# A change to a kernel

A Trainium2 kernel in raw Bass. Each change is traced through the code before it is run; then its result is given, and at the end why.

## The inputs

From the reference program:

~~~python
kernel_name = 'mk_xattn_seq_d2_seqx_r4_44d6f7'
~~~

The reference program's inputs, by name, type and shape:

~~~text
x: float32 [2, 512, 320]
ctx_768: float32 [2, 1024, 192]
L0_xattn_Wq: float32 [320, 320]
L0_xattn_Wk: float32 [192, 320]
L0_xattn_Wv: float32 [192, 320]
L0_xattn_Wq_ca: float32 [4, 320]
L0_xattn_Wk_ca: float32 [192, 320]
L0_xattn_Wv_ca: float32 [192, 320]
L0_xattn_Wout: float32 [320, 320]
L0_xattn_b_out: float32 [320]
L1_xattn_n1_g: float32 [320]
L1_xattn_n1_b: float32 [320]
L1_xattn_q1: float32 [320, 320]
L1_xattn_k1: float32 [320, 320]
L1_xattn_v1: float32 [320, 320]
L1_xattn_o1_w: float32 [320, 320]
L1_xattn_o1_b: float32 [320]
L1_xattn_n2_g: float32 [320]
L1_xattn_n2_b: float32 [320]
L1_xattn_q2: float32 [320, 320]
L1_xattn_k2: float32 [192, 320]
L1_xattn_v2: float32 [192, 320]
L1_xattn_o2_w: float32 [320, 320]
L1_xattn_o2_b: float32 [320]
L1_xattn_n3_g: float32 [320]
L1_xattn_n3_b: float32 [320]
L1_xattn_ff_w1: float32 [320, 2560]
L1_xattn_ff_b1: float32 [2560]
L1_xattn_ff_w2: float32 [1280, 320]
L1_xattn_ff_b2: float32 [320]
~~~

## The kernel

This version passes the check below. Parts that the changes do not touch are left out, as marked.

~~~python
import numpy as np
import concourse.bass as bass
from concourse import mybir
F32 = mybir.dt.float32
F32R = mybir.dt.float32r
ALU = mybir.AluOpType
ACT = mybir.ActivationFunctionType
AX = mybir.AxisListType
B, SQ, D = 2, 512, 320
SK, DC = 1024, 192
TOK = B * SQ
TT = TOK // 128
FTILES = [(0, 128), (128, 128), (256, 64)]
KF = len(FTILES)
CT, CP = 2, 96
NCA = 4
UQ = DC
H0, D0 = 8, 40
H1, D1 = 20, 16
FF = 4 * D
FT = FF // 128
EPS = 1e-5
RING = 4
PRING = 4
SLOTS = 4
SBANKS = (4, 5, 6)
W0, W1 = D0 + 2, D1 + 1
V0, V1 = H0 * W0 + 64 - W0, H1 * W1 + 32 - W1
OBANK = 7
# ... lines 30 to 51 left out
    def base(self, j):
        return 64 * (j % self.stack)
    def column(self, j, q):
        return (j % self.stack * self.inner + j // self.stack) * self.nqt + q
A_MAIN = Attention("main", H0, D0, 64, 1, SQ, 128, SK - NCA, 13)
A_CA = Attention("ca", H0, D0, 64, 1, UQ, 96, SQ, 10)
A_SELF = Attention("self", H1, D1, 32, 2, SQ, 128, SQ, 8)
A_CROSS = Attention("cross", H1, D1, 32, 2, SQ, 128, SK, 12)
class Group:
    def __init__(self, a, n, number):
        self.a, self.n, self.number = a, n, number
        self.turn = number % SLOTS
# ... lines 64 to 85 left out
    def pairs_to(self, i):
        return self.first_pair[i] + self.groups[i].a.kt * self.groups[i].a.pairs
    def chunks_at(self, s):
        reach = [s0 + self.groups[i].a.lead for s0, (i, t) in enumerate(self.steps[:s + 1])]
        before = max([self.lead - 1] + reach[:-1])
        return range(before + 1, max(before, reach[-1]) + 1)
    def chunk(self, c):
        if c < len(self.steps):
            i, t = self.steps[c]
            a = self.groups[i].a
            ended = i - 1 if t == 0 and i > 0 else None
            return ended, [(i, m) for m in range(t * a.per_step, (t + 1) * a.per_step)]
        return (len(self.groups) - 1 if c == len(self.steps) else None), []
S_FIRST = Stream("first", (A_MAIN, A_CA), 0)
S_SELF = Stream("self", (A_SELF,), 16)
S_CROSS = Stream("cross", (A_CROSS,), 26)
def build(nc, ins, out_dram):
    at = [16512]
    def place(name, shape, dt=F32, offset=None):
        size = int(np.prod(shape[1:])) * 4
        if offset is None:
            offset = at[0]
            at[0] += -(-size // 32) * 32
        return nc.alloc_sbuf_tensor_at(name, shape, dt, offset=offset)
    def region(size):
        start = at[0]
        at[0] += size
        return start
# ... lines 114 to 181 left out
    PS = nc.alloc_psum_tensor("PS", [128, 8, 512], F32)
    def dram(name, shape):
        return nc.dram_tensor(name, shape, F32, kind="Internal").ap()
# ... lines 185 to 189 left out
    def sem(name):
        count[0] += 1
        return nc.alloc_semaphore(name)
# ... lines 193 to 202 left out
    ALL_A, ALL_C, ALL_B = 16 * len(loads["a"]), 16 * len(loads["c"]), 16 * (len(loads["b"]) + 1)
    def rows_of(dst, b, m, c, n):
        f0, fn = FTILES[m]
        return dst[:, b * D + f0:b * D + f0 + fn, c:c + n].rearrange("t f n -> f t n")
    def feat_job(w, parts, ktiles, src, m, b, c, n, dst):
        f0, fn = FTILES[m]
        return dict(kind="s", mm=[(w[0:p, k, f0:f0 + fn], src(k, p)) for k, p in zip(range(ktiles), parts)],
                    m=fn, n=n, src=None, dst=rows_of(dst, b, m, c, n))
    XP = [128, 128, 64]
    CPS = [CP, CP]
    def x_cols(b):
        return lambda k, p: act_t[0:p, k, b * SQ:(b + 1) * SQ]
    def c_cols(b, c):
        return lambda k, p: ctx_t[0:p, k, b * SK + c:b * SK + c + 512]
    def v_job(mm, layer, dst, tile):
        return dict(kind="v", mm=mm, layer=layer, src=None, dst=dst[:, tile, :])
    C_FROM = 2 * B * KF
# ... lines 220 to 234 left out
    def second_jobs():
        jobs = []
        for b in range(B):
            for c in (0, 512):
                jobs += [feat_job(w_k2, CPS, CT, c_cols(b, c), m, b, c, 512, k2_d) for m in range(KF)]
            for t in range(8):
                jobs.append(v_job([(ctx_t[0:CP, k, b * SK + t * 128:b * SK + t * 128 + 128], w_v2[0:CP, k, :])
                                   for k in range(CT)], 1, v2c, b * 8 + t))
        return jobs
    def self_jobs():
        jobs = []
        for b in range(B):
            for m in range(KF):
                jobs.append(feat_job(w_s0, XP, KF, x_cols(b), m, b, 0, SQ, q1_d))
                jobs.append(feat_job(w_s1, XP, KF, x_cols(b), m, b, 0, SQ, k1_d))
        return jobs
    def self_value_jobs():
        jobs = []
        for b in range(B):
            for t in range(4):
                jobs.append(v_job([(act_t[0:p, k, (b * 4 + t) * 128:(b * 4 + t + 1) * 128], w_s2[0:p, k, :])
                                   for k, p in enumerate(XP)], 1, v1c, b * 4 + t))
        return jobs
    def cross_jobs():
        return [feat_job(w_s0, XP, KF, x_cols(b), m, b, 0, SQ, q2_d) for b in range(B) for m in range(KF)]
    class Projection:
        def __init__(self, name, jobs, banks=(0, 1, 2, 3), vbanks=(4, 5)):
# ... lines 262 to 278 left out
            self.padded = sem(name + "_padded") if nv else None
            if not ns:
                return
            self.high = sem(name + "_high")
            self.low = sem(name + "_low")
            self.stored = [sem(f"{name}_stored{s}") for s in range(RING)]
        def wait_stored(self, eng):
            for s in range(RING):
                n = len(range(s, self.ns, RING))
                if n:
                    eng.wait_ge(self.stored[s], 16 * n)
# ... lines 290 to 294 left out
    def share(ph, x, of):
        n = len(ph.jobs)
        return ph.jobs[x * n // of:(x + 1) * n // of]
    def split_bank(ph, j):
        return PS[0:j["m"], ph.banks[j["i"] % len(ph.banks)], 0:j["n"]]
    def value_bank(ph, j):
        return PS[:, ph.vbanks[j["i"] % 2], 0:D]
    def inputs_in(eng, ph, j):
        if ph is first and j["at"] == C_FROM:
            eng.wait_ge(loaded_c, ALL_C)
    def pe_projection(pe, ph, jobs=None):
        nb = len(ph.banks)
        for j in ph.jobs if jobs is None else jobs:
            inputs_in(pe, ph, j)
            if not j["mm"]:
                continue
            if j["kind"] == "s":
# ... lines 312 to 321 left out
    def heads_of(v, heads, w):
        return v[:, 0:heads * w].rearrange("p (h w) -> p h w", w=w)
# ... lines 324 to 343 left out
    def dve_projection(dve, ph, jobs=None):
        for j in ph.jobs if jobs is None else jobs:
            if j["kind"] == "s":
                i = j["i"]
                dve.wait_ge(ph.high, i + 1)
                nc.vector.tensor_tensor(split[0:j["m"], i % RING, 1, 0:j["n"]],
                                        split_bank(ph, j) if j["mm"] else j["src"],
                                        split[0:j["m"], i % RING, 0, 0:j["n"]].bitcast(F32),
                                        ALU.subtract).then_inc(ph.low, 1)
    def sp_projection(sp, ph, jobs=None):
        for j in ph.jobs if jobs is None else jobs:
            i = j["i"]
            if j["kind"] == "s":
                sp.wait_ge(ph.low, i + 1)
                sp.dma_start(j["dst"], split[0:j["m"], i % RING, :, 0:j["n"]].bitcast(F32)).then_inc(
                    ph.stored[i % RING], 16)
# ... lines 360 to 376 left out
    m_loaded = [sem(f"m_loaded{s}") for s in range(SLOTS)]
    first_ones, stack_ones, v1_set = sem("first_ones"), sem("stack_ones"), sem("v1_set")
    brought, m_brought = [0] * (2 * SLOTS), [0] * SLOTS
    for st in (S_FIRST, S_SELF, S_CROSS):
        for g in st.groups:
            if g.a is A_CA:
                g.place = g.n
                g.q_t = q_sl[g.n // 2][:, 512 * (g.n % 2):512 * (g.n % 2) + 512]
                g.k_t = k_sl[g.n // 2][:, 1024 * (g.n % 2):1024 * (g.n % 2) + 1024]
            else:
                s = g.number % SLOTS
                g.place = 2 * s
                g.q_t, g.k_t = q_sl[s][:, :], k_sl[s][:, :]
            brought[g.place] += 16 * 4 * g.a.stack
            m_brought[g.turn] += 16 * 2 * g.a.stack
            g.loads, g.m_loads = brought[g.place], m_brought[g.turn]
    def q_view(g):
        a = g.a
        return g.q_t[:, 0:a.inner * a.nq].rearrange("p (i n) -> p i n", i=a.inner)
    def k_view(g):
        a = g.a
        return g.k_t[:, 0:a.inner * a.row].rearrange("p (i n) -> p i n", i=a.inner)
    def sp_load_q(sp, g):
        a = g.a
        for e in range(a.stack):
            r0 = (g.n * a.stack + e) * a.d * a.inner
            both = a.qd[:, r0:r0 + a.d * a.inner, :].rearrange("s (d i) n -> s d (i n)", i=a.inner)
            f, w = a.base(e), a.inner * a.nq
            sp.dma_start(g.q_t[f:f + 2 * a.d, 0:w].bitcast(F32),
                         both[0].unsqueeze(1).to_broadcast([a.d, 2, w])).then_inc(q_loaded[g.place], 16)
            sp.dma_start(g.q_t[f + 2 * a.d:f + 3 * a.d, 0:w].bitcast(F32), both[1]).then_inc(q_loaded[g.place], 16)
    def sp_load_k(sp, g):
        a = g.a
        for e in range(a.stack):
            r0 = (g.n * a.stack + e) * a.d * a.inner
            both = a.kd[:, r0:r0 + a.d * a.inner, :].rearrange("s (d i) n -> s d (i n)", i=a.inner)
            f, w = a.base(e), a.inner * a.row
            sp.dma_start(g.k_t[f:f + 2 * a.d, 0:w].bitcast(F32),
                         both.rearrange("s d n -> d s n")).then_inc(q_loaded[g.place], 16)
            sp.dma_start(g.k_t[f + 2 * a.d:f + 3 * a.d, 0:w].bitcast(F32), both[0]).then_inc(q_loaded[g.place], 16)
    def sp_load_m(sp, st, i):
        g = st.groups[i]
        a = g.a
        sp.wait_ge(st.score_free, 3 + st.flip_use[i] + 1)
        cols = a.cols // a.stack
        for e in range(a.stack):
            for part in range(2):
                f = a.base(e) + a.rows + part
                sp.dma_start(g.q_t[f:f + 1, 0:cols * a.qt].bitcast(F32).rearrange("o (c n) -> o c n", n=a.qt),
                             msplit[e * cols:(e + 1) * cols, g.turn, part, 0:a.qt].bitcast(F32)).then_inc(
                    m_loaded[g.turn], 16)
    def sp_load(sp, st, i):
        sp_load_k(sp, st.groups[i])
        sp_load_q(sp, st.groups[i])
    def sp_first(sp):
        st = S_FIRST
        first.wait_stored(sp)
        sp.wait_ge(first_ones, 1)
        for i in range(SLOTS):
            sp_load(sp, st, i)
        for x in range(A_MAIN.kt + 1):
            sp_projection(sp, second, share(second, x, st.lead))
        sp_load_m(sp, st, 0)
        for x in range(A_MAIN.kt + 1, st.lead):
            sp_projection(sp, second, share(second, x, st.lead))
        nm = A_MAIN.groups
        for i in range(nm):
            sp_load_m(sp, st, i + 1)
            if i == nm - 1:
                sp_load_m(sp, st, nm + 1)
            sp.wait_ge(st.pair, st.pairs_to(i))
            if i + SLOTS < nm:
                sp_load(sp, st, i + SLOTS)
            else:
                c = nm + 2 * (i + SLOTS - nm)
                sp_load(sp, st, c)
                sp_load(sp, st, c + 1)
        for i in range(nm + 2, len(st.groups)):
            sp_load_m(sp, st, i)
    def sp_self(sp):
        st = S_SELF
        selfp.wait_stored(sp)
        sp.wait_ge(stack_ones, 1)
        for i in range(SLOTS - 1):
            sp_load(sp, st, i)
        sp_load_m(sp, st, 0)
        sp_load(sp, st, SLOTS - 1)
        for i in range(len(st.groups) - 1):
            sp_load_m(sp, st, i + 1)
            if i + SLOTS < len(st.groups):
                sp.wait_ge(st.pair, st.pairs_to(i))
                sp_load(sp, st, i + SLOTS)
    def sp_cross(sp):
        st, before = S_CROSS, S_SELF
        second.wait_stored(sp)
        for i in range(SLOTS):
            sp.wait_ge(before.pair, before.pairs_to(len(before.groups) - SLOTS + i))
            sp_load_k(sp, st.groups[i])
        sp_projection(sp, crossp)
        crossp.wait_stored(sp)
        for i in range(SLOTS):
            sp_load_q(sp, st.groups[i])
        sp_load_m(sp, st, 0)
        for i in range(len(st.groups) - 1):
            sp_load_m(sp, st, i + 1)
            if i + SLOTS < len(st.groups):
                sp.wait_ge(st.pair, st.pairs_to(i))
                sp_load(sp, st, i + SLOTS)
    def pe_attention(pe, st, side=None):
        pe.sem_inc(st.used, PRING)
        def item(i, m):
            g = st.groups[i]
            a = g.a
            j, q, c = a.items[m]
            k = st.item_use[i, m]
            if m == 0:
                pe.wait_ge(q_loaded[g.place], g.loads)
            pe.wait_ge(st.score_free, k + 1)
            c0, cn = a.chunks[c]
            f = a.base(j)
            nc.tensor.matmul(PS[0:a.qt, SBANKS[k % 3], 0:cn],
                             q_view(g)[f:f + a.rows, j // a.stack, q * a.qt:(q + 1) * a.qt],
                             k_view(g)[f:f + a.rows, j // a.stack, c0:c0 + cn],
                             start=True, stop=True).then_inc(st.score, 1)
        def flip(i):
            g = st.groups[i]
            a = g.a
            k = st.flip_use[i]
            pe.wait_ge(st.neg_ready, i + 1)
            pe.wait_ge(st.score_free, k + 1)
            nc.tensor.transpose(PS[0:a.cols, SBANKS[k % 3], 0:a.qt], negm[0:a.qt, g.turn, 0:a.cols],
                                ident[0:a.qt, 0:a.qt]).then_inc(st.score, 1)
        def maxima(chunks, part=0, of=1):
            for c in chunks:
                ended, items = st.chunk(c)
                for i, m in items[part * len(items) // of:(part + 1) * len(items) // of]:
                    item(i, m)
                if ended is not None and part == of - 1:
                    flip(ended)
        def scores(i, t, p):
            g = st.groups[i]
            a = g.a
            sz = a.size[t]
            if t == 0 and p == 0:
                pe.wait_ge(m_loaded[g.turn], g.m_loads)
            x = st.first_pair[i] + t * a.pairs + p
            pe.wait_ge(st.exp, x + 1)
            for half in range(2):
                j = 2 * p + half
                f = a.base(j)
                mm = nc.tensor.matmul(PS[0:sz, 2 * (x % 2) + half, 0:a.nq],
                                      k_view(g)[f:f + a.rows + 2, j // a.stack, t * 128:t * 128 + sz],
                                      q_view(g)[f:f + a.rows + 2, j // a.stack, :], start=True, stop=True)
            mm.then_inc(st.pair, 1)
        def values(i, t, p):
            g = st.groups[i]
            a = g.a
            sz, w = a.size[t], a.width
            if t == 0 and p == 0:
                pe.wait_ge(st.out_read, i + 1)
                if a is A_CA and g.n == 0:
                    pe.wait_ge(x_filled, TT)
            x = st.first_pair[i] + t * a.pairs + p
            pe.wait_ge(st.exp, x + 3)
            per = a.groups // B
            tile = g.n // per * (a.row // 128) + t
            for half in range(2):
                j = 2 * p + half
                h = g.n % per * a.g + j
                mm = nc.tensor.matmul(PS[w * j:w * j + w, OBANK, 0:a.nq],
                                      a.vc[0:sz, tile, a.vw * h:a.vw * h + w],
                                      probs[0:sz, x % PRING, half, 0:a.nq],
                                      start=(t == 0), stop=(t == a.kt - 1), tile_position=(0, w * j))
            mm.then_inc(st.used, 1)
        for x in range(st.lead):
            maxima([x])
            if side is not None:
                pe_projection(pe, side, share(side, x, st.lead))
        if side is not None:
            if side.ns:
                pe.wait_ge(side.low, side.ns)
            pe.wait_ge(side.padded, side.nv)
        one = st.groups[0].a.pairs == 1
        for s in range(2 if one else 1):
            for p in range(st.groups[0].a.pairs):
                scores(*st.steps[s], p)
        if one:
            for s in range(0, len(st.steps), 2):
                for u in (s, s + 1):
                    if u + 2 < len(st.steps):
                        scores(*st.steps[u + 2], 0)
                    maxima(st.chunks_at(u))
                values(*st.steps[s], 0)
                values(*st.steps[s + 1], 0)
        else:
            for s in range(len(st.steps)):
                for p in range(2):
                    if s + 1 < len(st.steps):
                        scores(*st.steps[s + 1], p)
                    maxima(st.chunks_at(s), p, 2)
                for p in range(2):
                    values(*st.steps[s], p)
    def act_attention(act, st):
        act.sem_inc(st.exp, 2)
        x = 0
        for i, t in st.steps:
            a = st.groups[i].a
            for p in range(a.pairs):
                act.wait_ge(st.pair, x + 1)
                act.wait_ge(st.used, x + 1)
                nc.scalar.activation(probs[0:a.size[t], x % PRING, :, 0:a.nq],
                                     PS[0:a.size[t], 2 * (x % 2):2 * (x % 2) + 2, 0:a.nq],
                                     ACT.Exp, scale=a.scale).then_inc(st.exp, 1)
                x += 1
    def dve_attention(dve, st, side=None):
        dve.sem_inc(st.score_free, 3)
        dve.sem_inc(st.out_read, 1)
        def negate(i):
            g = st.groups[i]
            a = g.a
            nch = len(a.chunks)
            dve.wait_ge(st.score_free, 3 + st.item_use[i, len(a.items) - 1] + 1)
            nc.vector.tensor_reduce(negm[0:a.qt, g.turn, 0:a.cols],
                                    maxp[0:a.qt, g.turn, 0:a.cols * nch].rearrange("p (c k) -> p c k", k=nch),
                                    AX.X, ALU.max, negate=True).then_inc(st.neg_ready, 1)
        def reduce(i, m):
            g = st.groups[i]
            a = g.a
            j, q, c = a.items[m]
            k = st.item_use[i, m]
            dve.wait_ge(st.score, k + 1)
            o = a.column(j, q) * len(a.chunks) + c
            nc.vector.tensor_reduce(maxp[0:a.qt, g.turn, o:o + 1], PS[0:a.qt, SBANKS[k % 3], 0:a.chunks[c][1]],
                                    AX.X, ALU.max).then_inc(st.score_free, 1)
        def halve(i):
            g = st.groups[i]
            a = g.a
            k = st.flip_use[i]
            dve.wait_ge(st.score, k + 1)
            src = PS[0:a.cols, SBANKS[k % 3], 0:a.qt]
            nc.vector.tensor_copy(msplit[0:a.cols, g.turn, 0, 0:a.qt], src).then_inc(st.m_high, 1)
            dve.wait_ge(st.m_high, i + 1)
            nc.vector.tensor_tensor(msplit[0:a.cols, g.turn, 1, 0:a.qt], src,
                                    msplit[0:a.cols, g.turn, 0, 0:a.qt].bitcast(F32),
                                    ALU.subtract).then_inc(st.score_free, 1)
        def maxima(chunks, normalising=None):
            for c in chunks:
                ended, items = st.chunk(c)
                if ended is not None:
                    negate(ended)
                for n, (i, m) in enumerate(items):
                    if n == 1 and normalising is not None:
                        normalise(*normalising)
                        normalising = None
                    reduce(i, m)
                if ended is not None:
                    halve(ended)
            if normalising is not None:
                normalise(*normalising)
        def normalise(i, part):
            g = st.groups[i]
            a = g.a
            n = a.nq // 32
            view = turned[:, 0:a.nq].rearrange("p (b r) -> p b r", r=32)
            if part == 0:
                dve.wait_ge(st.used, PRING + st.pairs_to(i))
                if i > 0:
                    before = st.groups[i - 1]
                    dve.wait_ge(before.a.out_done, before.n + 1)
                nc.vector.transpose(turned[:, 0:a.nq], PS[:, OBANK, 0:a.nq]).then_inc(st.out_read, 1)
            elif part == 1:
                dve.wait_ge(st.out_read, i + 2)
                nc.vector.reciprocal(recip[:, 0:n], view[:, :, 0]).then_inc(st.norm, 1)
            elif part == 2:
                dve.wait_ge(st.norm, 2 * i + 1)
                nc.vector.tensor_tensor(view, view, recip[:, 0:n].rearrange("p (b o) -> p b o", o=1)
                                        .to_broadcast([128, n, 32]), ALU.mult).then_inc(st.norm, 1)
            elif part == 3:
                dve.wait_ge(st.norm, 2 * i + 2)
                nc.vector.transpose(a.dest[:, g.n, 0:a.nq], turned[:, 0:a.nq]).then_inc(a.out_done, 1)
        for x in range(st.lead):
            maxima([x])
            if side is not None:
                dve_projection(dve, side, share(side, x, st.lead))
        for s, (i, t) in enumerate(st.steps):
            maxima(st.chunks_at(s), normalising=(i - 1, t) if t < 4 and i > 0 else None)
        for part in range(4):
            normalise(len(st.groups) - 1, part)
    x_blank, x_filled = sem("x_blank"), sem("x_filled")
    def pool_blank(v, heads, w, ones):
        nc.gpsimd.memset(v[:, :, heads * w:], 0.0)
        for c in ones:
            o = nc.gpsimd.memset(v[:, :, 0:heads * w].rearrange("p t (h w) -> p t h w", w=w)[:, :, :, c:c + 1], 1.0)
        return o
    def pool_x_values(pool):
        pool.wait_ge(first.low, first.ns)
        pool_blank(vxc, H0, W0, (0, 32)).then_inc(x_blank, 1)
        pool.wait_ge(x_blank, 1)
        pool.wait_ge(loaded_x, 16)
        for t in range(TT):
            v, o = resid[:, t, :].rearrange("p (h d) -> p h d", d=D0), heads_of(vxc[:, t, :], H0, W0)
            nc.gpsimd.tensor_copy(o[:, :, 1:32], v[:, :, 0:31])
            nc.gpsimd.tensor_copy(o[:, :, 33:42], v[:, :, 31:40]).then_inc(x_filled, 1)
        pool.wait_ge(x_filled, TT)
    def pool_rows_first(pool):
        for s in range(SLOTS):
            m = nc.gpsimd.memset(k_sl[s][96:128, :].bitcast(F32), 1.0)
        m.then_inc(first_ones, 1)
        pool.wait_ge(first_ones, 1)
    def pool_rows_stacked(pool):
        st = S_FIRST
        pool.wait_ge(st.used, PRING + st.all_pairs)
        pool_blank(v1c, H1, W1, (0,)).then_inc(v1_set, 1)
        pool.wait_ge(v1_set, 1)
        for s in range(SLOTS):
            for f in (32, 96):
                m = nc.gpsimd.memset(k_sl[s][f:f + 32, :].bitcast(F32), 1.0)
        m.then_inc(stack_ones, 1)
        pool.wait_ge(stack_ones, 1)
    ca_prod, ca_evac = sem("ca_prod"), sem("ca_evac")
    ca_chain = sem("ca_chain")
    ca_ready = sem("ca_ready")
    def pe_ca_weights(pe):
        pe.wait_ge(first.low, first.ns)
        for b in range(B):
            for i, w in enumerate((w_kca, w_vca)):
                for m, (f0, fn) in enumerate(FTILES):
                    for k in range(CT):
                        c0 = b * SK + SK - NCA
                        mm = nc.tensor.matmul(PS[0:fn, 2 * b + i, 4 * m:4 * m + 4], w[0:CP, k, f0:f0 + fn],
                                              ctx_t[0:CP, k, c0:c0 + NCA], start=(k == 0), stop=(k == CT - 1))
                mm.then_inc(ca_prod, 1)
        pe.wait_ge(ca_evac, 4)
        for b in range(B):
            for m, (f0, fn) in enumerate(FTILES):
                mm = nc.tensor.matmul(PS[0:32, 2 * b, 0:D], vbd[0:fn, b, m, :, :].rearrange("p h t -> p (h t)"),
                                      w_s1[0:fn, m, :], start=(m == 0), stop=(m == KF - 1))
            mm.then_inc(ca_prod, 1)
    def dve_ca_weights(dve):
        for b in range(B):
            for i, dst in enumerate((kbd, vbd)):
                dve.wait_ge(ca_prod, 2 * b + i + 1)
                for m, (f0, fn) in enumerate(FTILES):
                    o = nc.vector.tensor_tensor(dst[0:fn, b, m, :, :],
                                                hmask[0:fn, m, :].rearrange("p (h t) -> p h t", t=NCA),
                                                PS[0:fn, 2 * b + i, 4 * m:4 * m + 4].rearrange(
                                                    "p (o t) -> p o t", o=1).to_broadcast([fn, H0, NCA]), ALU.mult)
                o.then_inc(ca_evac, 1)
        for b in range(B):
            dve.wait_ge(ca_prod, 4 + b + 1)
            nc.vector.tensor_copy(vw[:, b, :], PS[0:32, 2 * b, 0:D]).then_inc(ca_evac, 1)
    def pe_ca_tail(pe):
        for b in range(B):
            pe.wait_ge(A_CA.out_done, A_CA.groups)
            if b:
                pe.wait_ge(ca_ready, 5 * b)
            for m, (f0, fn) in enumerate(FTILES):
                for g in range(4):
                    mm = nc.tensor.matmul(PS[0:fn, m, 0:UQ], w_pad_b[:, g, f0:f0 + fn], ca_t[:, b * 4 + g, :],
                                          start=(g == 0), stop=(g == 3))
                mm.then_inc(ca_prod, 1)
            pe.wait_ge(ca_ready, 5 * b + 3)
            for h in range(2):
                for m, (f0, fn) in enumerate(FTILES):
                    mm = nc.tensor.matmul(PS[0:CP, 3, 32 * h:32 * h + 32], q2t[0:fn, m, 96 * h:96 * h + 96],
                                          kbd[0:fn, b, m, :, :].rearrange("p h t -> p (h t)"),
                                          start=(m == 0), stop=(m == KF - 1))
            mm.then_inc(ca_prod, 1)
            pe.wait_ge(ca_evac, 6 + 2 * b + 2)
            for h in range(2):
                mm = nc.tensor.matmul(PS[0:32, 4, 0:SQ], p3[:, b, h, :], onehot[:, h, :],
                                      start=(h == 0), stop=(h == 1))
            mm.then_inc(ca_prod, 1)
    def act_ca_tail(act):
        for b in range(B):
            for m, (f0, fn) in enumerate(FTILES):
                act.wait_ge(ca_prod, 6 + 5 * b + m + 1)
                nc.scalar.copy(q2t[0:fn, m, :], PS[0:fn, m, 0:UQ]).then_inc(ca_ready, 1)
            act.wait_ge(ca_evac, 6 + 2 * b + 1)
            nc.scalar.activation(p3[:, b, :, :], s3[:, :, :], ACT.Exp, scale=A_CA.scale).then_inc(ca_ready, 1)
            act.wait_ge(ca_prod, 6 + 5 * b + 5)
            nc.scalar.copy(ep3[:, b, :], PS[0:32, 4, 0:SQ]).then_inc(ca_ready, 1)
    def dve_ca_tail(dve):
        for b in range(B):
            dve.wait_ge(ca_prod, 6 + 5 * b + 4)
            view = "p h (g t) -> p (h g) t"
            s_in = PS[0:CP, 3, 0:64].rearrange("p (g t) -> p g t", t=NCA)
            m16 = recip[0:CP, 0:16]
            nc.vector.tensor_reduce(m16, s_in, AX.X, ALU.max).then_inc(ca_chain, 1)
            dve.wait_ge(ca_chain, 3 * b + 1)
            nc.vector.tensor_tensor(s3[:, :, :].rearrange(view, t=NCA), s_in,
                                    m16.rearrange("p (g o) -> p g o", o=1).to_broadcast([CP, 16, NCA]),
                                    ALU.subtract).then_inc(ca_evac, 1)
            dve.wait_ge(ca_ready, 5 * b + 4)
            e = p3[:, b, :, :].rearrange(view, t=NCA)
            nc.vector.tensor_reduce(recip[0:CP, 16:32], e, AX.X, ALU.add).then_inc(ca_chain, 1)
            dve.wait_ge(ca_chain, 3 * b + 2)
            nc.vector.reciprocal(recip[0:CP, 0:16], recip[0:CP, 16:32]).then_inc(ca_chain, 1)
            dve.wait_ge(ca_chain, 3 * b + 3)
            nc.vector.tensor_tensor(e, e, recip[0:CP, 0:16].rearrange("p (g o) -> p g o", o=1)
                                    .to_broadcast([CP, 16, NCA]), ALU.mult).then_inc(ca_evac, 1)
    class Join:
        def __init__(self, groups, w, bias, norm, ca):
            self.groups, self.w, self.bias, self.norm, self.ca = groups, w, bias, norm, ca
            self.doubled = norm == 2
            self.ftiles = [(0, 128), (128, 128), (256, 128)] if self.doubled else FTILES
            self.base = norm * TT
            self.end = self.base + TT
        biased = sem("join_biased")
        product = sem("join_product")
        added = sem("join_added")
        chain = sem("join_chain")
        root = sem("join_root")
        normed = sem("join_normed")
        flipped = sem("join_flipped")
        ready = sem("join_ready")
    join0 = Join(4, w_pad_a, 0, 0, True)
    join1 = Join(5, w_pad_b, 1, 1, False)
    join2 = Join(5, w_pad_a, 2, 2, False)
    def pool_bias(pool, jn):
        for t in range(TT):
            o = nc.gpsimd.tensor_tensor(resid[:, t, :], resid[:, t, :], brows[:, jn.bias, :], ALU.add)
        o.then_inc(jn.biased, 1)
    def pe_join(pe, jn, a):
        pe.wait_ge(a.out_done, a.groups)
        if jn.ca:
            pe.wait_ge(ca_ready, 10)
        def product(t):
            b, c = t // 4, (t % 4) * 128
            if t >= 4:
                pe.wait_ge(jn.added, jn.base + t - 3)
            for g in range(jn.groups):
                mm = nc.tensor.matmul(PS[:, t % 4, 0:D], out_t[:, b * jn.groups + g, c:c + 128], jn.w[:, g, :],
                                      start=(g == 0), stop=(g == jn.groups - 1 and not jn.ca))
            if jn.ca:
                mm = nc.tensor.matmul(PS[:, t % 4, 0:D], ep3[:, b, c:c + 128], vw[:, b, :], start=False, stop=True)
            mm.then_inc(jn.product, 1)
        def flip(t):
            pe.wait_ge(jn.normed, jn.base + t + 1)
            if t >= 4:
                pe.wait_ge(jn.ready, jn.base + t - 3)
            for m, (f0, fn) in enumerate(jn.ftiles):
                mm = nc.tensor.transpose(PS[0:fn, 4 + t % 4, 128 * m:128 * m + 128], xhat[:, t % 2, f0:f0 + fn],
                                         ident[:, :])
            mm.then_inc(jn.flipped, 1)
        for t in range(TT + 2):
            if t < TT:
                product(t)
            if t >= 2:
                flip(t - 2)
    def dve_join(dve, jn):
        dve.wait_ge(jn.biased, jn.norm + 1)
        for t in range(TT):
            dve.wait_ge(jn.product, jn.base + t + 1)
            nc.vector.tensor_tensor(resid[:, t, :], PS[:, t % 4, 0:D], resid[:, t, :], ALU.add).then_inc(jn.added, 1)
            dve.wait_ge(jn.added, jn.base + t + 1)
# ... lines 833 to 847 left out
        def flipped(t):
            act.wait_ge(jn.flipped, jn.base + t + 1)
            for m, (f0, fn) in enumerate(jn.ftiles):
                c = 6 * jn.norm + m
                o = nc.scalar.activation(act_t[0:fn, m, t * 128:(t + 1) * 128],
                                         PS[0:fn, 4 + t % 4, 128 * m:128 * m + 128], ACT.Identity,
                                         bias=params[0:fn, c + 3:c + 4], scale=params[0:fn, c:c + 1])
            o.then_inc(jn.ready, 1)
# ... lines 856 to 865 left out
    def w1_part(w, m):
        return w[:, :, :].rearrange("p k (v f) -> p k v f", v=2)[:, :, :, m * 128:(m + 1) * 128]
    def ff_parts(kind, x):
        if kind == "act":
            return [w[:, 0:2, x * SQ:(x + 1) * SQ] for w in (act_t, act_high, act_low)]
        if kind == "rest":
            return [act_t[64:128, 2, x * SQ:(x + 1) * SQ], act_high[64:128, 2, x * SQ:(x + 1) * SQ],
                    act_high[64:128, 2, x * SQ:(x + 1) * SQ]]
        if kind == "w1":
            return [w1_part(w, x) for w in (w1_raw, w1_high, w1_low)]
        if kind == "w2":
            return [w[:, x, :] for w in (w2_raw, w2_high, w2_low)]
        return [w[:, x % FT, :] for w in (ff_raw, ff_high, ff_low)]
    def after_inner(i):
        parts = []
        if i < FT:
            parts += [("w1", i + 2)] if i + 2 < FT else []
            parts += [("w2", i)]
        if i == 4:
            parts += [("act", 1), ("rest", 1)]
        return parts
    BEFORE = [("act", 0), ("rest", 0), ("w1", 0), ("w1", 1)]
    FF_SPLITS = BEFORE + [p for i in range(B * FT) for p in after_inner(i) + [("inner", i)]]
    def is_split(kind, x):
        return FF_SPLITS.index((kind, x)) + 1
# ... lines 891 to 903 left out
    def dve_split(dve, kind, x):
        raw, high, low = ff_parts(kind, x)
        dve.wait_ge(split_high, is_split(kind, x))
        nc.vector.tensor_tensor(low, raw, high.bitcast(F32), ALU.subtract).then_inc(split_low, 1)
    UP_TERMS = [(w, k, a) for k in range(2)
# ... lines 909 to 926 left out
        def down(t):
            if t % 4 == 0:
                pe.wait_ge(split_low, is_split("inner", FT * (t // 4 + 1) - 1))
            if t >= 4:
                pe.wait_ge(ff_out, t - 3)
            rows = slice((t % 4) * 128, (t % 4 + 1) * 128)
            for m in range(FT):
                for n, (a, w) in enumerate(((ff_high, w2_high), (ff_high, w2_low), (ff_low, w2_high))):
                    mm = nc.tensor.matmul(PS[:, 4 + t % 4, 0:D], a[:, m, rows], w[:, m, :],
                                          start=(m == 0 and n == 0), stop=(m == FT - 1 and n == 2))
            mm.then_inc(ff_down, 1)
# ... lines 938 to 959 left out
        def result(t):
            dve.wait_ge(ff_down, t + 1)
            nc.vector.tensor_tensor(resid[:, t, :], PS[:, 4 + t % 4, 0:D], resid[:, t, :], ALU.add).then_inc(ff_out, 1)
# ... lines 963 to 1098 left out
def kernel(**inputs):
# ... lines 1100 to 1104 left out
    def tiles(a, p=128):
        n = -(-a.shape[0] // p)
        full = _np.zeros((n * p, a.shape[1]), a.dtype)
        full[:a.shape[0]] = a
        return full.reshape(n, p, a.shape[1]).transpose(1, 0, 2)
    def doubled(t):
        t = _np.array(t)
        t[64:128, 2] = t[0:64, 2]
        return t
    def by_group(w, heads, d, width):
        g = 128 // width
        full = _np.zeros((heads // g, 128, w.shape[1]), w.dtype)
        for h in range(heads):
            r = width * (h % g)
            full[h // g, r + 1:r + 1 + min(d, 31)] = w[h * d:h * d + min(d, 31)]
            if d > 31:
                full[h // g, r + 33:r + 33 + d - 31] = w[h * d + 31:(h + 1) * d]
        if heads // g < 5:
            full = _np.concatenate([full, _np.zeros((5 - heads // g, 128, w.shape[1]), w.dtype)])
        return full.transpose(1, 0, 2)
    def order(a):
        return _np.array([(n * a.g + a.stack * j + e) * a.d + f for n in range(a.heads // a.g)
                          for e in range(a.stack) for f in range(a.d) for j in range(a.inner)])
# ... lines 1128 to 1157 left out
    for name, a in feed.items():
        a = _np.ascontiguousarray(a)
        arrays[f"in_{name}"] = a
        args[name] = nc.dram_tensor(f"in_{name}", a.shape, _mybir.dt.from_np(a.dtype), kind="ExternalInput").ap()
    out = nc.dram_tensor("out_0", (TOK, D), _mybir.dt.float32, kind="ExternalOutput").ap()
# ... lines 1163 to 1166 left out
~~~

## The check

Each version is built for the chip and then run in the instruction-level simulator with its race detector on. The run must end, and the outputs must be finite and agree with the reference within bounds. A version can fail by a data race, a semaphore race, a deadlock, NaN or inf, wrong values, a read of memory that it has not written, or a refusal by the build. The simulator fills memory that was never written with NaN and refuses most reads of bytes that still belong to an earlier tile.

## Change 1, to the kernel above

~~~diff
--- before.py
+++ after.py
@@ -574,7 +574,6 @@
                     if s + 1 < len(st.steps):
                         scores(*st.steps[s + 1], p)
                     maxima(st.chunks_at(s), p, 2)
-                for p in range(2):
                     values(*st.steps[s], p)
     def act_attention(act, st):
         act.sem_inc(st.exp, 2)
@@ -629,6 +628,9 @@
                         normalise(*normalising)
                         normalising = None
                     reduce(i, m)
+                if normalising is not None:
+                    normalise(*normalising)
+                    normalising = None
                 if ended is not None:
                     halve(ended)
             if normalising is not None:
~~~

### Trace

1. Hunk list.
 - Hunk 1 (`pe_attention`, `else` branch, used by streams of two pairs: `A_SELF`, `A_CROSS`) drops the second `for p in range(2)`. The PE order per step becomes scores(s+1,0), maxima part 0, values(s,0), scores(s+1,1), maxima part 1, values(s,1). It touches banks 0-3, `SBANKS`, `OBANK`, and `exp`, `pair`, `used`, `out_read`, `score`, `score_free`.
 - Hunk 2 (`dve_attention.maxima`) runs a pending `normalise` before `halve(ended)` instead of after it. It touches `turned`, `recip`, `OBANK`, `out_read`, `norm`, `out_done`, and the time at which `msplit` is written.

2. Sizes. For self, 4 heads per group (`stack` 2, `inner` 2), 4 query tiles and one key chunk give 16 items. They are spread over kt=4 steps, so 4 items per step. For cross, 4x4x2=32 items over 8 steps also give 4. The body of `Attention.__init__` is left out, but a group's chunks `range(t * a.per_step, ...)` must cover its items. Part 0 is then items 0,1 and part 1 is items 2,3 plus the flip.

3. Can the exp/pair/used ring close on itself? `exp` starts at 2 and `used` at 4.
 - At s=0: scores x=2 needs exp>=3 (ACT 0), values x=0 needs exp>=3, scores x=3 needs exp>=4 (ACT 1), values x=1 needs exp>=4.
 - ACT x needs pair>=x+1 and used>=x+1. ACT 4 thus needs values 0, which PE issues before scores 4.
 - At a middle step s=20: scores 42 needs ACT 40, values 40 needs ACT 40, and ACT 40 needs values 36, issued at step 18. ACT 41 needs scores 41 from the previous step and values 37.
 - At the last step of self, s=39, there are no scores; values 78 and 79 wait for exp 81 and 82, reached by ACT 78 and 79.
 The ring stays open.

4. Does an early values(s,0) read probs too soon? Formerly scores(s+1,1) had already waited further ahead. `pe.wait_ge(st.exp, x + 3)` stands inside `values` itself, so slot x%4 is complete. Its reuse by ACT x+4 waits used>=x+5, i.e. values x done. Self's V tiles are covered by `side.padded`, waited for before the loop.

5. The dangerous wait is `pe.wait_ge(st.out_read, i + 1)` at t=0,p=0, which now sits before maxima part 1. Self, step s=4 (i=1): the chunk is 12, so ended=2 and the items belong to group 3.
 - PE: scores(5,0), items 0,1, then values(4,0) waiting out_read>=2.
 - DVE: negate(2), whose items are all reduced; reduce item 0; at n==1 normalise(0,0), which waits used>=4+8.
 - Those 8 values were issued through step 3, so DVE transposes and out_read becomes 2. PE goes on to items 2,3 and the flip; DVE reduces and halves.
 Item 0 needs only reduces three uses back, so the score banks do not block it.

6. Chunk without items: self step 32 (i=8,t=0) takes chunk 40, ended=9, items []. PE part 0 issues nothing, then values(32,0) waits out_read>=9, while flip(9) lies behind it. The old DVE order would run halve(9) first, waiting for that flip: a cycle. Hunk 2 puts normalise(7,0) first; it needs values only through step 31, already issued. DVE then halves after the flip. This closes precisely because of the second hunk. Steps 33-39 have empty chunks with no ended group; step 36 runs normalise(8,0) without any item.

7. Cross has lead 12, kt 8. Step (i,0) takes chunk t=4, with ended None; the group end falls at t=4, where `t < 4` gives no normalising. At step 72 (i=9,t=0) the chunk is empty and normalise(8,0) runs at once. No cycle appears.

8. First stream, which gets hunk 2 alone: CA has 2x2x1=4 items over kt=4, one per step, so normalise was after halve and now moves. Does it wait on a later PE instruction? normalise(i-1,0) needs all values of group i-1. kt is 8 or 4, so t=0 falls on an even step and those values precede `maxima(st.chunks_at(u))`. Where `chunks_at` is empty after the lead drops from 13 to 10, the retained final `if` runs it. halve(j) comes at about first(j)-6 for CA, before scores at first(j)-2, so `m_loaded` is still reached. Normalise runs once, since `normalising = None` follows it.

9. PSUM and same-engine hazards. OBANK quadrants 0,1 for p=0 and 2,3 for p=1 each keep their own start and stop over t. The Trainium skill's PSUM page makes written bits per bank and quadrant, so interleaving scores in banks 0-3 and items in 4-6 clears nothing there. The next group's first write waits out_read, which the DVE read of the whole OBANK raises. `turned` and `recip` keep their `out_done`, `out_read` and `norm` waits; halve keeps its `m_high` wait and uses other buffers.

10. SP: `sp_load_m` waits on score_free from halve, and `sp_load` on `pair`. Neither gains a dependency on values stuck behind that same load: at self step (i,3), scores of i+1 need halve(i+1) from step (i,0), already past.

11. Weighing: no fault found. The riskiest place is values(32,0) before flip(9), closed by `normalise(*normalising)` ahead of `halve(ended)`. The forecast is a pass.

Verdict before the run: it passes the check (chance of passing: 94 in 100).

### Result

The version passed the check. It also gave the right result on a Trainium2 chip.

## Why change 1 passed

A near version deadlocked:

~~~text
DeadlockException: Deadlock detected!
simulate(): machine quiescent with 19 timeline(s) still parked — deadlock:
  core 0 I-2909: parked on SemWait { wait: SyncWait { sync_type: semaphore, id: 156, ant_name: Some("self_out_read"), wait_mode: sem_ge_imm, wait_value: Some(9), wait_reg: None }, receive_overhead_ns: 12 }
  core 0 I-518: parked on SemWait { wait: SyncWait { sync_type: semaphore, id: 150, ant_name: Some("self_score_free"), wait_mode: sem_ge_imm, wait_value: Some(173), wait_reg: None }, receive_overhead_ns: 0 }
[cut]
~~~

From that version to this one:

~~~diff
--- before.py
+++ after.py
@@ -629,4 +629,7 @@
                         normalising = None
                     reduce(i, m)
+                if normalising is not None:
+                    normalise(*normalising)
+                    normalising = None
                 if ended is not None:
                     halve(ended)
~~~

The change is most exposed at self step 32 (i=8, t=0). Chunk 40 equals `len(self.steps)`, so it has no items and ends group 9. PE now issues `values(32, 0)` before the part that holds `flip(9)`. Those values wait at `pe.wait_ge(st.out_read, i + 1)`, that is 9, which the transpose in `normalise(7, 0)` supplies. The added `normalise(*normalising)` ahead of `halve(ended)` runs it first. It needs `used` only for values through step 31, all issued by then. DVE then halves after the flip.

The near version lacks these three lines. With no item, the `n == 1` branch never fires, so DVE enters `halve(9)` and waits for a flip that PE has not reached. The message shows `self_out_read` parked at 9, likely the PE wait in `values`. It also shows `self_score_free` parked at 173. Self has 160 items and 10 flips, so flip 9 is use 169 and 3 + 169 + 1 = 173, likely `sp_load_m` of group 9 waiting for that halve. The DVE wait is not in the printed part of the message. The deciding rule comes from the code: each queue stops at its wait, so work issued behind it cannot release it. The version also gave the right result on a chip.

The trace in hindsight. The forecast was right. Step 6 decided it: it found the empty chunk 40, the wait for 9 and the cycle that the added lines remove, and the near version's message bears this out. Step 5 has one false phrase: "Item 0 needs only reduces three uses back". Item 0 of group 3 has m == 0, so it also waits at `pe.wait_ge(q_loaded[g.place], g.loads)`. That is harmless, since `sp_self` issues this load right after `sp_load_m(sp, st, 0)`, before its main loop. The counts in steps 3, 7, 8 and 10 hold on recounting. Steps 2, 5, 6, 7 and 8 lean on the left-out `Attention.__init__` and the left-out part of `Stream` for items per step and chunk order. The result settles the doubt about a cycle.

To carry over. When one engine's waiting work is moved ahead of work that another engine awaits, check that the other engine's order moved too. Trace the tail step whose chunk has no items, where a call tied to the second item falls through.
